# A change to a kernel

A Trainium2 kernel in raw Bass. Each change is traced through the code before it is run; then its result is given, and at the end why.

## The inputs

From the reference program:

~~~python
kernel_name = 'mk_early_fusion_d1_tok_img768_r4_2cabc1'
~~~

The reference program's inputs, by name, type and shape:

~~~text
x: float32 [8, 3, 96, 96]
txt: float32 [8, 512, 192]
L0_tok_W: float32 [192, 768]
L0_tok_b: float32 [192]
L0_attn_Wq: float32 [192, 192]
L0_attn_Wk: float32 [192, 192]
L0_attn_Wv: float32 [192, 192]
L0_attn_Wo: float32 [192, 192]
L0_attn_gammas: float32 [3]
L0_attn_gn_weight: float32 [192]
L0_attn_gn_bias: float32 [192]
L0_ffn_router_w: float32 [16, 192]
L0_ffn_w1: float32 [192, 3072]
L0_ffn_w2: float32 [3072, 192]
~~~

## The kernel

This version passes the check below. Parts that the changes do not touch are left out, as marked.

~~~python
from contextlib import ExitStack
import concourse.bass as bass
from concourse import mybir
F32 = mybir.dt.float32
F32R = mybir.dt.float32r
ALU = mybir.AluOpType
ACT = mybir.ActivationFunctionType
AX = mybir.AxisListType
P = 128
B = 8
D = 192
IMG = 36
TXT = 512
L = IMG + TXT
NT = -(-L // P)
LAST = L - (NT - 1) * P
HALF = L // 2
H = 3
HD = D // H
KT = 6
# ... lines 21 to 25 left out
WIDTH = [LX - I * P for I in range(NT)]
OFF = [sum(WIDTH[:I]) for I in range(NT)]
PW = sum(WIDTH)
E = 16
EW = [128] * 8 + [256] * 8
TILE_E = [e for e in range(E) for _ in range(EW[e] // P)]
NW = len(TILE_E)
LAST_OF = [max(k for k in range(NW) if TILE_E[k] == e) for e in range(E)]
TOPK = 8
W1_SHARE = NW * P // B
W2_PART = NW // 4
CREDIT = 1
QK_W, V_W, O_W, R_W = 512, 256, D, E
AW = QK_W + V_W + O_W + R_W
# ... lines 40 to 42 left out
def nth(b, per, k):
    return b * per + k
def early_fusion(nc, patches, txt, tok_w, tok_b, gammas, gn_w, gn_b, attn_w, w1, w2, out):
    ctx = ExitStack()
    phase_a, staging = ExitStack(), ExitStack()
    def sb(name, shape, dt=F32, scope=ctx):
        return scope.enter_context(nc.sbuf_tensor(name, shape, dt))
    def sem(name):
        return ctx.enter_context(nc.semaphore(name))
    with ctx:
        h = sb("h", [P, B, NT, D])
        ident = sb("ident", [P, P])
        ps = ctx.enter_context(nc.psum_tensor("ps", [P, 8, 512], F32))
# ... lines 56 to 62 left out
        gam = sg("gam", [P, H])
        drow = sg("drow", [P, H, DECAY_L])
        staging.close()
        w1_hi, w1_lo = sb("w1_hi", [P, 2, NW * P], F32R), sb("w1_lo", [P, 2, NW * P], F32R)
        w_raw = sb("w_raw", [P, W2_PART * 256])
        w1_raw = w_raw[:, 0:2 * W1_SHARE].rearrange("p (c n) -> p c n", c=2)
# ... lines 69 to 89 stand in the diff
        lt = sa("lt", [E, NT * P])
        ct = sa("ct", [E, NT * P])
        st6, mv, veps = sa("st6", [P, NT, 6]), sa("mv", [P, NT, 2]), sa("veps", [P, NT])
        rstd = sa("rstd", [P, NT])
        st6b, mvb, vepsb, rstdb = sa("st6b", [P, NT, 6]), sa("mvb", [P, NT, 2]), sa("vepsb", [P, NT]), sa("rstdb", [P, NT])
        nmr, nmrb = sa("nmr", [P, NT]), sa("nmrb", [P, NT])
        neg_half, zeros = sa("neg_half", [P, NT]), sa("zeros", [P, NT])
# ... lines 97 to 100 left out
        den = [sa(f"den{i}", [P, NT]) for i in range(2)]
        inv_den = [sa(f"inv_den{i}", [P, NT]) for i in range(2)]
        gst, gmv, gtot = sa("gst", [P, 2, 12]), sa("gmv", [P, 2, 2]), sa("gtot", [P, 2, 2])
        gvar, grstd = sa("gvar", [P, 2]), sa("grstd", [P, 2])
        gscale, gshift, gtmp = sa("gscale", [P, 2]), sa("gshift", [P, 2]), sa("gtmp", [P, 2])
        gsub = sa("gsub", [P, 2])
        lmax, lsub, lexp = sa("lmax", [P, NT]), sa("lsub", [P, NT, E]), sa("lexp", [P, NT, E])
# ... lines 108 to 124 stand in the diff
        comb_dram = nc.dram_tensor("comb_dram", [B, E, L], F32).ap()
        ld_aw, ld_pat, ld_gam, ld_gn = sem("ld_aw"), [sem("ld_pat0"), sem("ld_pat1")], sem("ld_gam"), sem("ld_gn")
        ld_h0, ld_h = sem("ld_h0"), sem("ld_h")
        consts = sem("consts")
        decay_built, decay_stored, ld_decay = sem("decay_built"), sem("decay_stored"), sem("ld_decay")
# ... lines 130 to 132 left out
        ln2_rstd, ln2_normed = sem("ln2_rstd"), sem("ln2_normed")
# ... lines 134 to 137 left out
        exp_done, den_ready, probs_ready = sem("exp_done"), sem("den_ready"), sem("probs_ready")
        pt_done, pt_copied = sem("pt_done"), sem("pt_copied")
        o_done, o_copied = sem("o_done"), sem("o_copied")
        gn_part, gn_sum, gn_var, gn_rstd = sem("gn_part"), sem("gn_sum"), sem("gn_var"), sem("gn_rstd")
        y_coeff, y_hi, y_lo = sem("y_coeff"), sem("y_hi"), sem("y_lo")
        wo_done, wo_added, ln2_var, xn2_ready = sem("wo_done"), sem("wo_added"), sem("ln2_var"), sem("xn2_ready")
        x2t_done, x2_hi, x2_lo, x2_stored = sem("x2t_done"), sem("x2_hi"), sem("x2_lo"), sem("x2_stored")
        lg_done, lt_copied, lgn_done, l_sub, l_exp = sem("lg_done"), sem("lt_copied"), sem("lgn_done"), sem("l_sub"), sem("l_exp")
        comb_ready, ct_done, ct_copied, ct_stored = sem("comb_ready"), sem("ct_done"), sem("ct_copied"), sem("ct_stored")
        phase = sem("phase")
        tick = {n: sem(f"tick_{n}") for n in ("dve", "pool", "pe")}
        ld_w1, ld_w2, w1_split = sem("ld_w1"), sem("ld_w2"), sem("w1_split")
        w2_hi_ready, w2_lo_ready, w2_split = sem("w2_hi_ready"), sem("w2_lo_ready"), sem("w2_split")
        ld_x2, ld_gate = sem("ld_x2"), [sem(f"ld_gate{i}") for i in range(4)]
        up_done, gelu_done, gated, act_hi_ready, act_lo_ready = sem("up_done"), sem("gelu_done"), sem("gated"), sem("act_hi_ready"), sem("act_lo_ready")
        down_done, acc_a_copied, acc_r_copied = sem("down_done"), sem("acc_a_copied"), sem("acc_r_copied")
        outt_done, out_ready, out_stored = sem("outt_done"), sem("out_ready"), sem("out_stored")
# ... lines 155 to 157 left out
        def iterations(eng, body):
            body(0, tail=False, router=False, more=True)
            body(1, tail=True, router=False, more=True)
            with eng.Fori(2, B - 1) as b:
                body(b, tail=True, router=True, more=True)
            body(B - 1, tail=True, router=True, more=False)
        def end_of_phase_a(eng):
            eng.drain().then_inc(phase, 1)
            eng.wait_ge(phase, 5)
# ... lines 167 to 169 left out
        def _(sp):
            def load_h(b0, b1, s):
                src = txt[b0:b1]
                sp.dma_start(h[IMG:P, b0:b1, 0, :], src[:, 0:P - IMG, :].rearrange("b p d -> p b d")).then_inc(s, 16)
                for I in range(1, NT - 1):
                    lo = I * P - IMG
                    sp.dma_start(h[:, b0:b1, I, :], src[:, lo:lo + P, :].rearrange("b p d -> p b d")).then_inc(s, 16)
                sp.dma_start(h[0:LAST, b0:b1, NT - 1, :], src[:, TXT - LAST:TXT, :].rearrange("b p d -> p b d")).then_inc(s, 16)
            sp.dma_start(gam[:, :], gammas.partition_broadcast(P)).then_inc(ld_gam, 16)
            for i in range(2):
                part = slice(i * KT // 2, (i + 1) * KT // 2)
                sp.dma_start(pat[:, part, :], patches[:, part, :]).then_inc(ld_pat[i], 16)
                sp.dma_start(tokw[:, part, :], tok_w[:, part, :]).then_inc(ld_pat[i], 16)
            sp.dma_start(tokb[:, :], tok_b).then_inc(ld_pat[1], 16)
            load_h(0, 1, ld_h0)
            sp.dma_start(aw_raw[:, :, :], attn_w).then_inc(ld_aw, 16)
            load_h(1, B, ld_h)
            sp.dma_start(w1_raw, w1[:, :, 0:W1_SHARE]).then_inc(ld_w1, 16)
            sp.dma_start(gnw[:, :], gn_w).then_inc(ld_gn, 16)
            sp.dma_start(gnb[:, :], gn_b).then_inc(ld_gn, 16)
            sp.wait_ge(decay_built, 1)
            sp.dma_start(decay_rows.rearrange("h (p l) -> p h l", l=DECAY_L), drow[:, :, :]).then_inc(decay_stored, 16)
# ... lines 192 to 228 stand in the diff
                    sp.wait_ge(gated, nth(b, NW, last) if e >= 4 else nth(b - 1, NW, last))
# ... lines 230 to 244 stand in the diff
            with sp.Fori(1, B) as b:
                gates(b, 0)
                store_out(b - 1)
            store_out(B - 1)
            sp.wait_ge(out_stored, 32 * B)
        @block.gpsimd
        def _(pool):
# ... lines 252 to 268 left out
            def halve_w1(b):
                pool.wait_ge(ld_w1, nth(b, 16, 16))
# ... lines 271 to 281 left out
                last.then_inc(w1_split, 1)
# ... lines 283 to 285 left out
            def gn_coefficients(t):
                pool.wait_ge(gn_var, nth(t, 1, 1))
                pool.tensor_tensor(grstd[:, :], gvar[:, :], neg_half[:, 0:2], ALU.pow)
                pool.drain()
                pool.tensor_tensor(gscale[:, :], grstd[:, :], gnw[:, :], ALU.mult)
                pool.drain()
                pool.tensor_tensor(gsub[:, :], gtot[:, :, 0], gscale[:, :], ALU.mult)
                pool.drain()
                pool.tensor_tensor(gshift[:, :], gnb[:, :], gsub[:, :], ALU.subtract).then_inc(y_coeff, 1)
# ... lines 295 to 297 left out
            def body(b, tail, router, more):
                if router:
                    second_norm(b - 2)
                if more:
                    rstd_of(b + 1, ln1_var, rstd, mv, veps, nmr, ln1_rstd)
                halve_w1(b)
                if tail:
                    gn_coefficients(b - 1)
# ... lines 306 to 313 stand in the diff
            for q in range(1, NW // W2_PART):
                part = slice(q * W2_PART, (q + 1) * W2_PART)
                src = w2_others[:, (q - 1) * W2_PART:q * W2_PART, :]
                pool.tensor_copy(w2_hi[:, part, :], src[:, :, 0:P])
                pool.tensor_copy(w2_r[:, part, :], src[:, :, P:256])
                pool.drain()
                pool.tensor_tensor(w2_lo[:, part, :], src[:, :, 0:P], w2_hi[:, part, :], ALU.subtract)
# ... lines 321 to 323 left out
        def _(sc_eng):
            a = sc_eng
            def copy(dst, src):
                return a.activation(dst, src, ACT.Copy)
            a.wait_ge(ld_aw, 16)
            copy(aw_hi[:, :, :], aw_raw[:, :, :]).then_inc(aw_hi_ready, 1)
# ... lines 330 to 332 left out
            def norm_apply(b, rs, nmean, rs_ready, dst, normed):
                a.wait_ge(rs_ready, nth(b, 1, 1))
                for I in range(NT):
                    r = rows(I)
                    last = a.activation(dst[:r, I, 0:D], tokens(h, b, I), ACT.Identity, bias=nmean[:r, I:I + 1],
                                        scale=rs[:r, I:I + 1])
                last.then_inc(normed, 1)
            def x_hi(b):
                a.wait_ge(xt_ext, nth(b, 2, 1))
                copy(xa_hi[:, :], psf[:, 0:LX]).then_inc(xt_hi, 1)
                a.wait_ge(xt_ext, nth(b, 2, 2))
                copy(xb[:, :], psf[:, 1024:1024 + LX]).then_inc(xt_hi, 1)
# ... lines 345 to 348 left out
            def qk_round(b):
                for i, (dst, bank) in enumerate(((q01_hi, 4), (k01_hi, 6), (q2, 0), (k2_hi, 2))):
                    a.wait_ge(qk_done, nth(b, 4, i + 1))
                    copy(two(dst[:, :]), halves(bank)).then_inc(qk_hi, 1)
            def v_copy(b, parts):
                for i, (bank, t0, n) in enumerate(((5, 0, 2), (4, 2, 2), (3, 4, 1))):
# ... lines 355 to 360 left out
                    copy(v[:r, t0:t0 + n, P + HD:3 * P], src[:, :, HD:256]).then_inc(v_copied, 1)
            def exps(b, hh, tiles=range(NT)):
                s = hh % 2
                if hh == 0 and not (isinstance(b, int) and b == 0):
                    a.wait_ge(pt_done, nth(b - 1, 4 * H, 4 * H))
                for I in tiles:
                    if I == 0:
                        a.wait_ge(nm_ready, nth(b, 2 * H, 2 * hh + 1))
                    elif I == 1:
                        a.wait_ge(nm_ready, nth(b, 2 * H, 2 * hh + 2))
                        a.activation(zero_score[s][:, :], nm[s][:, :], ACT.Exp)
                    r = rows(I)
                    cols = slice(OFF[I], OFF[I] + WIDTH[I])
                    last = a.activation(pr[s][:r, cols], sc[s][:r, cols], ACT.Exp, bias=nm[s][:r, I:I + 1],
                                        accum_out=row_sum[s][:r, I:I + 1])
                    if I == NT - 1:
                        last.then_inc(exp_done, 1)
            def pt_copy(b, hh, groups=(0, 1, 2, 3)):
                for g in groups:
                    a.wait_ge(pt_done, nth(b, 4 * H, 4 * hh + g + 1))
# ... lines 381 to 390 left out
            def o_copy(b, i):
                a.wait_ge(o_done, nth(b, 2, i + 1))
                if i == 0 and not (isinstance(b, int) and b == 0):
                    a.wait_ge(y_lo, nth(b - 1, 2, 1))
                tail = 64 * i
                copy(ot[:, i, 0:512], ps[:, 6, :])
                copy(ot[:, i, 512:L], ps[:, 7, tail:tail + LAST]).then_inc(o_copied, 1)
            def y_round(t):
                a.wait_ge(y_coeff, nth(t, 1, 1))
                for i, dst in enumerate((y01_hi, y2)):
                    a.activation(dst[:, :], ot[:, i, :], ACT.Identity, bias=gshift[:, i:i + 1], scale=gscale[:, i:i + 1])
                    a.activation(ot[:, i, :], ot[:, i, :], ACT.Identity, bias=gshift[:, i:i + 1],
                                 scale=gscale[:, i:i + 1]).then_inc(y_hi, 1)
            def x2_round(t):
                a.wait_ge(x2t_done, nth(t, 3, 1))
                a.wait_ge(x2_stored, CREDIT + 16 * t)
                copy(x2[:, 0, 512:L], ps[:, 4, 0:LAST])
                copy(x2[:, 2, 512:L], ps[:, 4, 64:64 + LAST]).then_inc(x2_hi, 1)
                a.wait_ge(x2t_done, nth(t, 3, 2))
                copy(x2[:, 0, 0:512], ps[:, 6, :]).then_inc(x2_hi, 1)
                a.wait_ge(x2t_done, nth(t, 3, 3))
                copy(x2[:, 2, 0:512], ps[:, 7, :]).then_inc(x2_hi, 1)
            def logits_copy(t):
                a.wait_ge(lg_done, nth(t, 1, 1))
                copy(lt[:, 0:L].rearrange("p (a n) -> p a n", a=2), ps[0:E, 6:8, 0:HALF]).then_inc(lt_copied, 1)
# ... lines 416 to 426 stand in the diff
                if tail:
                    pt_copy(t, 2, (0, 1))
                if router:
                    norm_apply(u, rstdb, nmrb, ln2_rstd, xn2, ln2_normed)
                if tail:
                    pt_copy(t, 2, (2, 3))
                exps(b, 0)
# ... lines 434 to 446 left out
                exps(b, 1, (3, 4))
                if router:
                    logits_exp(u)
                if more:
                    norm_apply(b + 1, rstd, nmr, ln1_rstd, xn, ln1_normed)
                pt_copy(b, 1, (0, 1))
                exps(b, 2, (0,))
# ... lines 454 to 479 stand in the diff
            x_hi(0)
            iterations(a, body)
            drain(B - 1, B - 2)
            end_of_phase_a(a)
            copy(w2_hi[:, 0:W2_PART, :], w2_first[:, :, 0:P])
            copy(w2_r[:, 0:W2_PART, :], w2_first[:, :, P:256]).then_inc(w2_hi_ready, 1)
            def gelu(b, k):
                a.wait_ge(up_done, nth(b, NW, k + 1))
                if k >= 3 or not isinstance(b, int) or b:
                    a.wait_ge(act_lo_ready, nth(b, NW, k - 2))
                a.activation(act[k % 3][:, :, :], ps[:, 2 * (k % 2):2 * (k % 2) + 2, 0:HALF],
                             ACT.Gelu_apprx_tanh).then_inc(gelu_done, 1)
            def act_round(b, k):
                a.wait_ge(gated, nth(b, NW, k + 1))
                if k >= 3 or not isinstance(b, int) or b:
# ... lines 495 to 513 stand in the diff
            ffn(B - 1, False)
        @block.vector
        def _(dve):
            dve.memset(drow[:, :, :], 0.0)
            dve.drain()
# ... lines 519 to 534 left out
            dve.tensor_tensor(aw_lo[:, :, :], aw_raw[:, :, :], aw_hi[:, :, :], ALU.subtract).then_inc(aw_lo_ready, 1)
# ... lines 536 to 542 left out
            def norm_join(s6, m2, ve, signal):
# ... lines 544 to 546 left out
                dve.tensor_scalar(ve[:, :], m2[:, :, 1], EPS, None, ALU.add).then_inc(signal, 1)
# ... lines 548 to 570 left out
            for I in range(NT):
                dve.memset(lower_count[:, I:I + 1], float((P - 1) * I))
                for t in (0, 1):
                    if I:
                        at = OFF[I] + WIDTH[I] - (NT - 1)
# ... lines 576 to 634 left out
            def gn_partial(t):
                dve.wait_ge(o_copied, nth(t, 2, 2))
                for i in range(2):
                    for j in range(2):
                        dve.bn_stats(gst[:, i, 6 * j:6 * j + 6], ot[:, i, j * HALF:(j + 1) * HALF])
                dve.drain()
                for i in range(2):
                    dve.bn_aggr(gmv[:, i, :], gst[:, i, :])
                dve.drain()
                dve.tensor_tensor(gtmp[:, :], gmv[:, :, 0], gmv[:, :, 0], ALU.mult)
                dve.drain()
                dve.tensor_tensor(gmv[:, :, 1], gmv[:, :, 1], gtmp[:, :], ALU.add).then_inc(gn_part, 1)
            def gn_variance(t):
                dve.wait_ge(gn_sum, nth(t, 1, 1))
                dve.tensor_copy(gtot[:, :, :], ps[:, 2, GN_AT:GN_AT + 4].rearrange("p (i k) -> p i k", i=2))
                dve.drain()
                dve.tensor_tensor(gtmp[:, :], gtot[:, :, 0], gtot[:, :, 0], ALU.mult)
                dve.drain()
                dve.tensor_tensor(gvar[:, :], gtot[:, :, 1], gtmp[:, :], ALU.subtract)
                dve.drain()
                dve.tensor_scalar(gvar[:, :], gvar[:, :], 0.0, EPS, ALU.max, ALU.add).then_inc(gn_var, 1)
# ... lines 656 to 659 left out
            def add_attention(t):
                for i, (bank, t0, n) in enumerate(((4, 0, 2), (5, 2, 2), (7, 4, 1))):
                    r = P if n == 2 else LAST
                    dve.wait_ge(wo_done, nth(t, 3, i + 1))
                    dst = h[:r, bass.ds(t, 1), t0:t0 + n, :].rearrange("p a t d -> p (a t) d")
                    src = ps[:r, bank, 0:256 * n].rearrange("p (t d) -> p t d", t=n)[:, :, 0:D]
                    dve.tensor_tensor(dst, src, dst, ALU.add).then_inc(wo_added, 1)
                dve.drain()
            def x2_rest(t):
                dve.wait_ge(x2_hi, nth(t, 3, 1))
                sub(x2[:, 1, 512:L], ps[:, 4, 0:LAST], x2[:, 0, 512:L])
                sub(x2[HD:P, 2, 512:L], ps[HD:P, 4, 64:64 + LAST], x2[HD:P, 2, 512:L]).then_inc(x2_lo, 1)
                dve.wait_ge(x2_hi, nth(t, 3, 2))
                sub(x2[:, 1, 0:512], ps[:, 6, :], x2[:, 0, 0:512]).then_inc(x2_lo, 1)
                dve.wait_ge(x2_hi, nth(t, 3, 3))
                sub(x2[HD:P, 2, 0:512], ps[HD:P, 7, :], x2[HD:P, 2, 0:512]).then_inc(x2_lo, 1)
            def wide(ap, n):
                return ap.unsqueeze(2).broadcast_to([P, NT, n])
            def router_shift(t):
# ... lines 679 to 682 left out
                dve.tensor_tensor(lsub[:, :, :], logits, wide(lmax[:, :], E), ALU.subtract).then_inc(l_sub, 1)
            def router_choose(t):
# ... lines 685 to 698 left out
                dve.tensor_tensor(comb[:, :, :], chosen[:, :, :], wide(tinv[:, :], E), ALU.mult).then_inc(comb_ready, 1)
            def body(b, tail, router, more):
# ... lines 701 to 725 left out
                if tail:
                    gn_variance(t)
                apply_decay(b, 2)
                if router:
                    router_choose(u)
                if tail:
                    y_rest(t)
# ... lines 733 to 749 stand in the diff
                router_shift(t)
                router_choose(t)
            x_ext(0)
            x_lo(0)
            iterations(dve, body)
            drain(B - 1, B - 2)
            end_of_phase_a(dve)
            dve.wait_ge(w2_hi_ready, 1)
            sub(w2_lo[:, 0:W2_PART, :], w2_first[:, :, 0:P], w2_hi[:, 0:W2_PART, :])
            sub(w2_r[:, 0:W2_PART, HD:P], w2_first[:, :, P + HD:256], w2_r[:, 0:W2_PART, HD:P]).then_inc(w2_lo_ready, 1)
            def weigh(b, k):
                e = TILE_E[k]
                dve.wait_ge(gelu_done, nth(b, NW, k + 1))
                dve.wait_ge(ld_gate[e % 4], 16 * (b * (E // 4) + e // 4 + 1))
                dve.tensor_tensor(act[k % 3][:, :, :], act[k % 3][:, :, :], gate[e % 4][:, :, :],
                                  ALU.mult).then_inc(gated, 1)
            def act_rest(b, k):
# ... lines 767 to 799 stand in the diff
            ffn(B - 1, False)
        @block.tensor
        def _(pe):
            def mm(dst, w, x, start, stop):
# ... lines 804 to 818 left out
            for b in range(B):
                at = (b % 2) * D
# ... lines 821 to 826 left out
            def x_transpose(b):
                pe.wait_ge(xn_ready, nth(b, 1, 1))
                if not isinstance(b, int) or b:
                    pe.wait_ge(decayed, nth(b - 1, NT * H, NT * H))
                for c in range(2):
                    for I in range(NT):
                        r = rows(I)
                        bank, at = (2 * c, I * P) if I < NT - 1 else (2 * c + 1, 0)
                        last = pe.transpose(ps[:, bank, at:at + r], xn[:r, I, c * P:(c + 1) * P], ident[:r, :r])
                    last.then_inc(xt_done, 1)
            def qk(b, tail, router):
                for tile, bank in ((0, 4), (1, 6), (2, 0), (3, 2)):
                    if bank == 4:
                        pe.wait_ge(xt_lo, nth(b, 2, 2))
                        if router:
                            pe.wait_ge(wo_added, nth(b - 2, 3, 3))
                    if bank == 6 and tail:
                        pe.wait_ge(o_copied, nth(b - 1, 2, 1))
# ... lines 845 to 850 left out
            def values(b, tail, router, parts):
                ah, al, bh, bl = weights(QK_W, QK_W + V_W)
                for I in parts:
                    if I == 0:
                        if tail:
                            pe.wait_ge(pt_copied, nth(b - 1, 4 * H, 4 * H))
# ... lines 857 to 860 left out
                    if I == NT - 1:
                        pe.wait_ge(decayed, nth(b, NT * H, 2 * NT))
                    r = P if I < NT - 1 else KEY_LAST
                    c = slice(I * P, I * P + r)
                    bank, at = (5 - I // 2, (I % 2) * 256) if I < NT - 1 else (3, 0)
# ... lines 866 to 869 left out
            def scores(b, hh, tail, router):
# ... lines 871 to 876 left out
                for I in range(NT):
                    if hh == 0 and I < 2:
                        pe.wait_ge(qk_lo, nth(b, 4, 3 + I))
                    elif hh and I in (0, 1, 2):
                        k = (hh - 1) * NT + (1, 2, NT)[I]
                        pe.wait_ge(decayed, nth(b, NT * H, k))
# ... lines 883 to 890 left out
                    if I == 0:
                        parts = [(ps[:, 0, 0:HALF], 0, HALF), (ps[:, 1, 0:HALF], HALF, L)]
                    elif I == 1:
                        parts = [(ps[:, 2, 0:n], P, L)]
                    else:
                        parts = [(ps[:r, 3, S_AT[I]:S_AT[I] + n], I * P, L)]
# ... lines 897 to 900 left out
            def gn_sums(t, head, router):
                if head:
                    pe.wait_ge(decayed, nth(t + 1, NT * H, NT + 2))
                if router:
                    pe.wait_ge(l_sub, nth(t - 1, 1, 1))
                pe.wait_ge(gn_part, nth(t, 1, 1))
                mm(ps[:, 2, GN_AT:GN_AT + 4], head_mean[:, :], gmv[:, :, :].rearrange("p i k -> p (i k)"), True, True).then_inc(gn_sum, 1)
            def project(t, head, router):
                b = t + 1
                ah, al, bh, bl = weights(QK_W + V_W, QK_W + V_W + O_W)
                pe.wait_ge(y_lo, nth(t, 2, 2))
# ... lines 912 to 923 stand in the diff
                    last = series(ps[:r, bank, at:at + D],
                                  [(y01_hi[:, c], ah), (y01_hi[:, c], al), (y01_lo[:, c], ah), (y2[:, c], bh), (y2[:, c], bl)])
                    if I in (1, 3, 4):
                        last.then_inc(wo_done, 1)
            def probs_transpose(b, hh, groups=(0, 1, 2, 3)):
                s = hh % 2
                def tile(dst, I, J):
                    n = P if J < NT - 1 else KEY_LAST
                    r, at = rows(I), OFF[I] + (J - I) * P
                    return pe.transpose(dst, pr[s][:r, at:at + n], ident[:r, :r])
                for g in groups:
                    if g == 0:
                        pe.wait_ge(probs_ready, nth(b, H, hh + 1))
# ... lines 937 to 942 left out
                    elif g == 2:
                        pe.wait_ge(pt_copied, nth(b, 4 * H, 4 * hh + 1))
                        for I in range(4):
                            last = tile(ps[:, 5, I * P:(I + 1) * P], I, 3)
                    else:
                        pe.wait_ge(pt_copied, nth(b, 4 * H, 4 * hh + 2))
# ... lines 949 to 952 left out
            def attend(b, hh):
                first, last_head = hh != 1, hh != 0
                tail = 64 if hh == 2 else 0
                cols = slice(hh * P, (hh + 1) * P)
                pe.wait_ge(pt_copied, nth(b, 4 * H, 4 * hh + 2))
                mm(ps[:, 6, :], v[:KEY_LAST, 4, cols], pt[:KEY_LAST, 0, :], first, False)
                mm(ps[:, 7, tail:tail + LAST], v[:KEY_LAST, 4, cols], pt[:KEY_LAST, 1, 0:LAST], first, last_head)
                mm(ps[:, 6, 0:3 * P], v[:, 2, cols], pt[:, 1, 64:64 + 3 * P], False, False)
                pe.wait_ge(pt_copied, nth(b, 4 * H, 4 * hh + 3))
                mm(ps[:, 6, :], v[:, 3, cols], pt[:, 2, :], False, False)
                pe.wait_ge(pt_copied, nth(b, 4 * H, 4 * hh + 4))
                mm(ps[:, 6, 0:2 * P], v[:, 1, cols], pt[:, 3, 0:2 * P], False, False)
                last = mm(ps[:, 6, 0:P], v[:, 0, cols], pt[:, 3, 2 * P:3 * P], False, last_head)
                if last_head:
                    last.then_inc(o_done, 1)
# ... lines 968 to 985 left out
            def logits_transpose(u, head):
                pe.wait_ge(lt_copied, nth(u, 1, 1))
                if head:
                    pe.wait_ge(decayed, nth(u + 2, NT * H, NT + 2))
                apart(pe, "pe")
                for I in range(NT):
# ... lines 992 to 1003 stand in the diff
                t, u = b - 1, b - 2
                qk(b, tail, router)
                if tail:
                    pe.wait_ge(qk_lo, nth(b, 4, 1))
                    probs_transpose(t, 2, (0, 1))
                scores(b, 0, tail, router)
                if tail:
# ... lines 1011 to 1014 left out
                if router:
                    pe.wait_ge(o_copied, nth(t, 2, 2))
                    pe.wait_ge(pt_copied, nth(t, 4 * H, 4 * H))
# ... lines 1018 to 1027 left out
                if tail and not router:
                    pe.wait_ge(o_copied, nth(t, 2, 2))
                attend(b, 0)
                if tail:
                    gn_sums(t, True, router)
                pe.wait_ge(pt_copied, nth(b, 4 * H, 4))
                probs_transpose(b, 1, (0, 1))
                scores(b, 2, tail, router)
                probs_transpose(b, 1, (2, 3))
                attend(b, 1)
# ... lines 1038 to 1097 stand in the diff
            def ffn(b, more):
                for k in range(NW):
                    if 2 <= k < NW - 2:
                        up(b, k + 2)
                    elif k >= NW - 2 and more:
# ... lines 1103 to 1109 stand in the diff
                    r = rows(I)
                    bank, at = (4, I * P) if I < NT - 1 else (5, 0)
                    pe.transpose(ps[:r, bank, at:at + P], out_a[:, I * P:I * P + r], ident[:, :])
# ... lines 1113 to 1118 stand in the diff
            ffn(0, True)
            with pe.Fori(1, B - 1) as b:
                ffn(b, True)
            ffn(B - 1, False)
LG_AT = L - P
GN_AT = LG_AT + NT * E
S_AT = {2: 0, 3: L - 2 * P, 4: (L - 2 * P) + (L - 3 * P)}
def _stack(np, wt):
    return np.ascontiguousarray(np.stack([wt[0:128], np.concatenate([wt[128:192], wt[128:192]])], axis=1))
def kernel(x, txt, L0_tok_W, L0_tok_b, L0_attn_Wq, L0_attn_Wk, L0_attn_Wv, L0_attn_Wo, L0_attn_gammas,
# ... lines 1129 to 1137 left out
    w2 = f(L0_ffn_w2).reshape(NW, P, D).transpose(1, 0, 2)
# ... lines 1139 to 1159 left out
~~~

## The check

Each version is built for the chip and then run in the instruction-level simulator with its race detector on. The run must end, and the outputs must be finite and agree with the reference within bounds. A version can fail by a data race, a semaphore race, a deadlock, NaN or inf, wrong values, a read of memory that it has not written, or a refusal by the build. The simulator fills memory that was never written with NaN and refuses most reads of bytes that still belong to an earlier tile.

## Change 1, to the kernel above

~~~diff
--- before.py
+++ after.py
@@ -69,21 +69,23 @@
         w2_first = w_raw[:, :].rearrange("p (k n) -> p k n", k=W2_PART)
         def sa(name, shape, dt=F32):
             return sb(name, shape, dt, phase_a)
-        aw_hi, aw_lo = sa("aw_hi", [P, 2, AW], F32R), sa("aw_lo", [P, 2, AW], F32R)
         decay = sa("decay", [P, H, L])
-        head_mean = sa("head_mean", [P, P])
-        gnw, gnb = sa("gnw", [P, 2]), sa("gnb", [P, 2])
-        lower_count = sa("lower_count", [P, NT])
-        xn, xn2 = sa("xn", [P, NT, 256]), sa("xn2", [P, NT, 256])
+        xn = sa("xn", [P, NT, 256])
         xa_hi, xa_lo, xb = sa("xa_hi", [P, LX], F32R), sa("xa_lo", [P, LX], F32R), sa("xb", [P, LX], F32R)
         q01_hi, q01_lo = sa("q01_hi", [P, L], F32R), sa("q01_lo", [P, L], F32R)
         k01_hi, k01_lo = sa("k01_hi", [P, L], F32R), sa("k01_lo", [P, L], F32R)
         q2 = sa("q2", [P, L], F32R)
         k2_hi, k2_lo = sa("k2_hi", [P, L], F32R), sa("k2_lo", [P, L], F32R)
+        sc = [sa(f"sc{i}", [P, PW]) for i in range(2)]
+        pr1 = sa("pr1", [P, PW])
         v = sa("v", [P, NT, 3 * P])
-        sc = [sa(f"sc{i}", [P, PW]) for i in range(2)]
-        pr = [sa(f"pr{i}", [P, PW]) for i in range(2)]
         pt = sa("pt", [P, 4, 512])
+        pr = [sa("pr0", [P, PW]), pr1]
+        aw_hi, aw_lo = sa("aw_hi", [P, 2, AW], F32R), sa("aw_lo", [P, 2, AW], F32R)
+        head_mean = sa("head_mean", [P, P])
+        gnw, gnb = sa("gnw", [P, 2]), sa("gnb", [P, 2])
+        lower_count = sa("lower_count", [P, NT])
+        xn2 = sa("xn2", [P, NT, 256])
         ot = sa("ot", [P, 2, L])
         y01_hi, y01_lo, y2 = sa("y01_hi", [P, L], F32R), sa("y01_lo", [P, L], F32R), sa("y2", [P, L], F32R)
         x2 = sa("x2", [P, 3, L], F32R)
@@ -108,17 +110,17 @@
         top, left = sa("top", [P, NT, TOPK]), sa("left", [P, NT, E])
         chosen, tsum, tinv, comb = sa("chosen", [P, NT, E]), sa("tsum", [P, NT]), sa("tinv", [P, NT]), sa("comb", [P, NT, E])
         phase_a.close()
-        w2_hi, w2_lo = sb("w2_hi", [P, NW, P], F32R), sb("w2_lo", [P, NW, P], F32R)
-        w2_r = sb("w2_r", [P, NW, P], F32R)
         w2_staging = ExitStack()
         sb("x2_first", [P, B - 3, 3, L], F32, w2_staging)
         w2_others = sb("w2_others", [P, NW - W2_PART, 256], F32, w2_staging)
         w2_staging.close()
         x2_all = sb("x2_all", [P, B, 3, L], F32R)
+        gate = [sb(f"gate{i}", [P, 2, HALF]) for i in range(4)]
         act = [sb(f"act{i}", [P, 2, HALF]) for i in range(3)]
         act_hi = [sb(f"act_hi{i}", [P, 2, HALF], F32R) for i in range(3)]
         act_lo = [sb(f"act_lo{i}", [P, 2, HALF], F32R) for i in range(3)]
-        gate = [sb(f"gate{i}", [P, 2, HALF]) for i in range(4)]
+        w2_hi, w2_lo = sb("w2_hi", [P, NW, P], F32R), sb("w2_lo", [P, NW, P], F32R)
+        w2_r = sb("w2_r", [P, NW, P], F32R)
         out_a, out_r, out_t = sb("out_a", [P, L]), sb("out_r", [P, L]), sb("out_t", [P, NT, HD])
         decay_rows = nc.dram_tensor("decay_rows", [H, P * DECAY_L], F32).ap()
         x2_dram = nc.dram_tensor("x2_dram", [B, P, 3 * L], F32).ap()
@@ -192,37 +194,47 @@
             sp.wait_ge(decay_stored, 16)
             shifted = decay_rows[:, 127:127 + P * (DECAY_L - 1)].rearrange("h (p l) -> p h l", l=DECAY_L - 1)
             sp.dma_start(decay[:, :, :], shifted[:, :, 0:L]).then_inc(ld_decay, 16)
-            def store_routed(u):
+            def store_x2(u):
                 sp.wait_ge(x2_lo, nth(u, 3, 3))
                 sp.dma_start(x2_dram[bass.ds(u, 1), :, :].rearrange("a p n -> p (a n)"),
                              x2[:, :, :].rearrange("p c n -> p (c n)").bitcast(F32)).then_inc(x2_stored, 16)
+            def store_ct(u):
                 sp.wait_ge(ct_copied, CREDIT + nth(u, 1, 1))
                 sp.dma_start(comb_dram[bass.ds(u, 1), :, :].rearrange("a e n -> e (a n)"),
                              ct[:, 0:L]).then_inc(ct_stored, 16)
-            def body(b, tail, router, more):
-                sp.wait_ge(w1_split, nth(b, 1, 1))
-                if more:
-                    sp.dma_start(w1_raw, w1[:, :, bass.ds((b + 1) * W1_SHARE, W1_SHARE)]).then_inc(ld_w1, 16)
-                else:
-                    sp.dma_start(w2_first, w2[:, 0:W2_PART, :]).then_inc(ld_w2, 16)
-                if router:
-                    store_routed(b - 2)
-            iterations(sp, body)
-            store_routed(B - 2)
-            store_routed(B - 1)
-            sp.wait_ge(x2_stored, CREDIT + 16 * B)
-            sp.wait_ge(ct_stored, CREDIT + 16 * B)
-            sp.wait_ge(ld_w2, 16)
-            end_of_phase_a(sp)
             def load_x2(b):
                 if b:
                     sp.wait_ge(ld_x2, 16 * b)
                 sp.dma_start(x2_all[:, b, :, :].bitcast(F32), x2_dram[b].rearrange("p (c n) -> p c n", c=3)).then_inc(ld_x2, 16)
+            def body(b, tail, router, more):
+                sp.wait_ge(w1_split, nth(b, 1, 1))
+                if more:
+                    sp.dma_start(w1_raw, w1[:, :, bass.ds((b + 1) * W1_SHARE, W1_SHARE)]).then_inc(ld_w1, 16)
+                else:
+                    sp.dma_start(w2_first, w2[:, 0:W2_PART, :]).then_inc(ld_w2, 16)
+                if router:
+                    store_x2(b - 2)
+                    store_ct(b - 2)
+            iterations(sp, body)
+            sp.wait_ge(exp_done, nth(B - 1, H, H))
+            sp.wait_ge(o_done, nth(B - 1, 2, 1))
+            sp.wait_ge(x2_stored, CREDIT + 16 * (B - 2))
             load_x2(0)
+            sp.wait_ge(ld_w2, 16)
+            sp.dma_start(w2_others[:, :, :], w2[:, W2_PART:NW, :]).then_inc(ld_w2, 16)
+            load_x2(1)
+            sp.wait_ge(o_done, nth(B - 1, 2, 2))
+            sp.wait_ge(ct_stored, CREDIT + 16 * (B - 2))
             for e in range(4):
                 sp.dma_start(gate[e][:, :, :].rearrange("p a n -> p (a n)"),
                              comb_dram[0, e, :].partition_broadcast(P)).then_inc(ld_gate[e], 16)
-            sp.dma_start(w2_others[:, :, :], w2[:, W2_PART:NW, :]).then_inc(ld_w2, 16)
+            for b in range(2, B - 3):
+                load_x2(b)
+            store_x2(B - 2)
+            store_ct(B - 2)
+            store_x2(B - 1)
+            store_ct(B - 1)
+            end_of_phase_a(sp)
             def gates(b, first, end=E):
                 for e in range(first, end):
                     last = LAST_OF[(e - 4) % E] + 1
@@ -230,15 +242,14 @@
                     src = comb_dram[bass.ds(b, 1), e, :].rearrange("a n -> (a n)").partition_broadcast(P)
                     sp.dma_start(gate[e % 4][:, :, :].rearrange("p a n -> p (a n)"), src).then_inc(ld_gate[e % 4], 16)
             def store_out(b):
-                sp.wait_ge(out_ready, nth(b, 1, 1))
+                sp.wait_ge(out_ready, nth(b, 2, 2))
                 dst = out[bass.ds(b, 1), :, :].rearrange("a n d -> (a n) d")
                 src = h[:, bass.ds(b, 1), :, :].rearrange("p a t d -> p (a t) d")
                 sp.dma_start(dst[0:(NT - 1) * P, :].rearrange("(t p) d -> p t d", p=P), src[:, 0:NT - 1, :]).then_inc(out_stored, 16)
                 sp.dma_start(dst[(NT - 1) * P:L, :], src[0:LAST, NT - 1, :]).then_inc(out_stored, 16)
-            for b in range(1, B - 3):
-                gates(0, 2 * b + 2, 2 * b + 4)
-                load_x2(b)
-            gates(0, 2 * (B - 3) + 2)
+            gates(0, 4)
+            sp.wait_ge(x2_stored, CREDIT + 16 * B)
+            sp.wait_ge(ct_stored, CREDIT + 16 * B)
             sp.wait_ge(w2_split, NW // W2_PART - 1)
             for b in range(B - 3, B):
                 load_x2(b)
@@ -306,8 +317,8 @@
                 if more:
                     twice(b + 1, ln1_normed, xn, xn_ready)
             iterations(pool, body)
+            gn_coefficients(B - 1)
             second_norm(B - 2)
-            gn_coefficients(B - 1)
             second_norm(B - 1)
             end_of_phase_a(pool)
             pool.wait_ge(ld_w2, 32)
@@ -416,11 +427,11 @@
             def logits_exp(t):
                 a.wait_ge(l_sub, nth(t, 1, 1))
                 a.activation(lexp[:, :, :], lsub[:, :, :], ACT.Exp).then_inc(l_exp, 1)
-            def comb_copy(t):
+            def comb_copy(t, bank):
                 a.wait_ge(ct_done, nth(t, 1, 1))
                 a.wait_ge(ct_stored, CREDIT + 16 * t)
-                copy(ct[:, 0:512], ps[0:E, 6, :])
-                copy(ct[:, 512:NT * P], ps[0:E, 7, 0:P]).then_inc(ct_copied, 1)
+                copy(ct[:, 0:512], ps[0:E, bank, :])
+                copy(ct[:, 512:NT * P], ps[0:E, bank + 1, 0:P]).then_inc(ct_copied, 1)
             def body(b, tail, router, more):
                 t, u = b - 1, b - 2
                 qk_round(b)
@@ -454,26 +465,29 @@
                 pt_copy(b, 1, (2, 3))
                 if tail:
                     y_round(t)
+                if not more:
+                    exps(b, 2, (1, 2, 3, 4))
                 o_copy(b, 0)
                 if more:
                     x_hi(b + 1)
                 if router:
-                    comb_copy(u)
-                exps(b, 2, (1, 2, 3, 4))
+                    comb_copy(u, 6)
+                if more:
+                    exps(b, 2, (1, 2, 3, 4))
             def drain(t, u):
                 pt_copy(t, 2)
+                o_copy(t, 1)
+                y_round(t)
                 norm_apply(u, rstdb, nmrb, ln2_rstd, xn2, ln2_normed)
-                o_copy(t, 1)
                 x2_round(u)
-                y_round(t)
+                norm_apply(t, rstdb, nmrb, ln2_rstd, xn2, ln2_normed)
                 logits_copy(u)
                 logits_exp(u)
-                norm_apply(t, rstdb, nmrb, ln2_rstd, xn2, ln2_normed)
-                comb_copy(u)
                 x2_round(t)
                 logits_copy(t)
+                comb_copy(u, 4)
                 logits_exp(t)
-                comb_copy(t)
+                comb_copy(t, 6)
             for s in (x2_stored, ct_stored, ct_copied):
                 a.sem_inc(s, CREDIT)
             norm_apply(0, rstd, nmr, ln1_rstd, xn, ln1_normed)
@@ -495,19 +509,20 @@
                     a.wait_ge(down_done, nth(b, NW, k - 2))
                 copy(act_hi[k % 3][:, :, :], act[k % 3][:, :, :]).then_inc(act_hi_ready, 1)
             def ffn(b, more):
-                gelu(b, 1)
                 for k in range(1, NW - 1):
                     gelu(b, k + 1)
                     act_round(b, k)
                 if more:
                     gelu(b + 1, 0)
                 act_round(b, NW - 1)
+                if more:
+                    act_round(b + 1, 0)
+                    gelu(b + 1, 1)
                 a.wait_ge(down_done, nth(b, NW, NW))
                 copy(out_a[:, :].rearrange("p (a n) -> p a n", a=2), ps[:, 4:6, 0:HALF]).then_inc(acc_a_copied, 1)
-                if more:
-                    act_round(b + 1, 0)
             gelu(0, 0)
             act_round(0, 0)
+            gelu(0, 1)
             ffn(0, True)
             with a.Fori(1, B - 1) as b:
                 ffn(b, True)
@@ -733,17 +748,19 @@
                 if more:
                     x_ext(b + 1)
                     x_lo(b + 1)
-                if tail:
+                if tail and more:
                     add_attention(t)
                 normalise(b, 2)
             def drain(t, u):
+                gn_partial(t)
+                add_attention(u)
+                gn_variance(t)
                 norm_stats(u, st6b, mvb, vepsb, ln2_var)
-                gn_partial(t)
-                x2_rest(u)
-                gn_variance(t)
                 y_rest(t)
                 add_attention(t)
+                dve.wait_ge(ln2_rstd, nth(u, 1, 1))
                 norm_stats(t, st6b, mvb, vepsb, ln2_var)
+                x2_rest(u)
                 router_shift(u)
                 router_choose(u)
                 x2_rest(t)
@@ -767,33 +784,36 @@
                 dve.wait_ge(act_hi_ready, nth(b, NW, k + 1))
                 sub(act_lo[k % 3][:, :, :], act[k % 3][:, :, :], act_hi[k % 3][:, :, :]).then_inc(act_lo_ready, 1)
             def ffn(b, more):
-                weigh(b, 1)
                 for k in range(1, NW - 1):
                     weigh(b, k + 1)
                     act_rest(b, k)
                 if more:
                     weigh(b + 1, 0)
                 act_rest(b, NW - 1)
+                if more:
+                    act_rest(b + 1, 0)
                 dve.wait_ge(down_done, nth(b, NW, NW))
                 dve.tensor_copy(out_r[:, :].rearrange("p (a n) -> p a n", a=2), ps[:, 6:8, 0:HALF]).then_inc(acc_r_copied, 1)
                 if more:
-                    act_rest(b + 1, 0)
+                    weigh(b + 1, 1)
                 dve.wait_ge(outt_done, nth(b, 1, 1))
                 groups = []
-                for r, t0, n, bank_a, bank_r in ((P, 0, NT - 1, 4, 6), (LAST, NT - 1, 1, 5, 7)):
+                for r, t0, n, bank in ((P, 0, NT - 1, 4), (LAST, NT - 1, 1, 5)):
                     hb = h[:r, bass.ds(b, 1), t0:t0 + n, :].rearrange("p a t d -> p (a t) d")
-                    main = ps[:r, bank_a, 0:P * n].rearrange("p (t d) -> p t d", t=n)
-                    rest = ps[:r, bank_r, 0:P * n].rearrange("p (t d) -> p t d", t=n)
-                    part = out_t[:r, t0:t0 + n, :]
-                    groups.append((hb, rest, part))
+                    main = ps[:r, bank, 0:P * n].rearrange("p (t d) -> p t d", t=n)
+                    rest = ps[:r, bank + 2, 0:P * n].rearrange("p (t d) -> p t d", t=n)
+                    groups.append((hb, rest, out_t[:r, t0:t0 + n, :]))
+                    last = dve.tensor_tensor(hb[:, :, 0:P], main, hb[:, :, 0:P], ALU.add)
+                last.then_inc(out_ready, 1)
+                for hb, rest, part in groups:
                     dve.tensor_tensor(part, rest[:, :, HD:P], hb[:, :, P:D], ALU.add)
-                    dve.tensor_tensor(hb[:, :, 0:P], main, hb[:, :, 0:P], ALU.add)
                 dve.drain()
                 for hb, rest, part in groups:
                     last = dve.tensor_tensor(hb[:, :, P:D], rest[:, :, 0:HD], part, ALU.add)
                 last.then_inc(out_ready, 1)
             weigh(0, 0)
             act_rest(0, 0)
+            weigh(0, 1)
             ffn(0, True)
             with dve.Fori(1, B - 1) as b:
                 ffn(b, True)
@@ -912,12 +932,12 @@
                 if head:
                     pe.wait_ge(pt_copied, nth(b, 4 * H, 8))
                 for I in range(NT):
-                    if I == NT - 1 and not head:
-                        pe.wait_ge(lt_copied, nth(t - 1, 1, 1))
-                    elif I == NT - 1 and router:
+                    if I == NT - 1 and head and router:
                         pe.wait_ge(ct_copied, CREDIT + nth(b - 2, 1, 1))
+                    elif I == NT - 1 and head:
+                        pe.wait_ge(o_copied, nth(b, 2, 1))
                     elif I == NT - 1:
-                        pe.wait_ge(o_copied, nth(b, 2, 1))
+                        pe.wait_ge(o_copied, nth(B - 1, 2, 2))
                     r = rows(I)
                     c = slice(I * P, I * P + r)
                     bank, at = (4 + I // 2, (I % 2) * 256) if I < NT - 1 else (7, 0)
@@ -992,12 +1012,12 @@
                     at = LG_AT + I * E
                     last = pe.transpose(ps[:, 2, at:at + E], lt[:, I * P:(I + 1) * P], ident[0:E, 0:E])
                 last.then_inc(lgn_done, 1)
-            def comb_transpose(u, head):
+            def comb_transpose(u, head, first):
                 pe.wait_ge(comb_ready, nth(u, 1, 1))
                 if head:
                     pe.wait_ge(o_copied, nth(u + 2, 2, 1))
                 for I in range(NT):
-                    bank, at = (6, I * P) if I < NT - 1 else (7, 0)
+                    bank, at = (first, I * P) if I < NT - 1 else (first + 1, 0)
                     last = pe.transpose(ps[0:E, bank, at:at + P], comb[:, I, :], ident[:, :])
                 last.then_inc(ct_done, 1)
             def body(b, tail, router, more):
@@ -1038,60 +1058,64 @@
                 if more:
                     x_transpose(b + 1)
                 if router:
-                    comb_transpose(u, True)
-                if tail:
+                    comb_transpose(u, True, 6)
+                if tail and more:
                     project(t, True, router)
             def drain(t, u):
+                probs_transpose(t, 2)
+                pe.wait_ge(ct_copied, CREDIT + nth(u - 1, 1, 1))
+                attend(t, 2)
+                project(u, False, True)
+                gn_sums(t, False, False)
                 pe.wait_ge(wo_added, nth(u, 3, 3))
-                probs_transpose(t, 2)
-                attend(t, 2)
-                pe.wait_ge(o_copied, nth(t, 2, 2))
+                project(t, False, True)
+                pe.wait_ge(wo_added, nth(t, 3, 3))
                 x2_transpose(u)
-                gn_sums(t, False, False)
                 logits(u)
-                project(t, False, True)
                 pe.wait_ge(gn_var, nth(t, 1, 1))
                 logits_transpose(u, False)
-                pe.wait_ge(wo_added, nth(t, 3, 3))
-                comb_transpose(u, False)
-                pe.wait_ge(ct_copied, CREDIT + nth(u, 1, 1))
                 x2_transpose(t)
                 logits(t)
+                comb_transpose(u, False, 4)
                 pe.wait_ge(l_sub, nth(u, 1, 1))
                 logits_transpose(t, False)
-                comb_transpose(t, False)
+                comb_transpose(t, False, 6)
             x_transpose(0)
             iterations(pe, body)
             drain(B - 1, B - 2)
             end_of_phase_a(pe)
             pe.wait_ge(w1_split, B)
-            def up(b, k):
-                if k == 0:
+            def up(b, k, parts=(0, 1)):
+                if k == 0 and 0 in parts:
                     pe.wait_ge(ld_x2, 16 * (b + 1))
                 if k >= 2 or not isinstance(b, int) or b:
                     pe.wait_ge(gelu_done, nth(b, NW, k - 1))
                 w = slice(k * P, (k + 1) * P)
-                for n in range(2):
+                for n in parts:
                     def x(c):
                         return x2_all[:, bass.ds(b, 1), c, n * HALF:(n + 1) * HALF].rearrange("p a n -> p (a n)")
                     last = series(ps[:, 2 * (k % 2) + n, 0:HALF],
                                   [(w1_hi[:, 0, w], x(0)), (w1_lo[:, 0, w], x(0)), (w1_hi[:, 0, w], x(1)),
                                    (w1_hi[:, 1, w], x(2)), (w1_lo[:, 1, w], x(2))])
-                last.then_inc(up_done, 1)
+                if 1 in parts:
+                    last.then_inc(up_done, 1)
             def down(b, k):
                 pe.wait_ge(act_lo_ready, nth(b, NW, k + 1))
                 if isinstance(b, int) and b == 0 and k == 0:
                     pe.wait_ge(w2_lo_ready, 1)
                 elif isinstance(b, int) and b == 0 and k % W2_PART == 0:
                     pe.wait_ge(w2_split, k // W2_PART)
-                if k == 0 and (not isinstance(b, int) or b):
-                    pe.wait_ge(out_ready, nth(b - 1, 1, 1))
                 first, last_k = k == 0, k == NW - 1
                 hi, lo = act_hi[k % 3], act_lo[k % 3]
+                if k == 0 and (not isinstance(b, int) or b):
+                    pe.wait_ge(out_ready, nth(b - 1, 2, 1))
                 for n in range(2):
                     mm(ps[:, 4 + n, 0:HALF], w2_hi[:, k, :], hi[:, n, :], first, False)
                     mm(ps[:, 4 + n, 0:HALF], w2_lo[:, k, :], hi[:, n, :], False, False)
                     mm(ps[:, 4 + n, 0:HALF], w2_hi[:, k, :], lo[:, n, :], False, last_k)
+                if k == 0 and (not isinstance(b, int) or b):
+                    pe.wait_ge(out_ready, nth(b - 1, 2, 2))
+                for n in range(2):
                     mm(ps[:, 6 + n, 0:HALF], w2_r[:, k, :], hi[:, n, :], first, False)
                     last = mm(ps[:, 6 + n, 0:HALF], w2_r[:, k, :], lo[:, n, :], False, last_k)
                 last.then_inc(down_done, 1)
@@ -1103,7 +1127,7 @@
                         up(b + 1, k + 2 - NW)
                     down(b, k)
                 if more:
-                    up(b + 1, 2)
+                    up(b + 1, 2, (0,))
                 pe.wait_ge(acc_a_copied, nth(b, 1, 1))
                 pe.wait_ge(acc_r_copied, nth(b, 1, 1))
                 for I in range(NT):
@@ -1113,6 +1137,7 @@
                     last = pe.transpose(ps[:r, bank + 2, at:at + P], out_r[:, I * P:I * P + r], ident[:, :])
                 last.then_inc(outt_done, 1)
                 if more:
+                    up(b + 1, 2, (1,))
                     up(b + 1, 3)
             for k in range(4):
                 up(0, k)
~~~

### Trace

1. The hunks in order.
   - Layout: phase A tensors are reordered. `gate` follows `x2_all`; `w2_hi`, `w2_lo` and `w2_r` move behind `act_lo`.
   - SP: `store_routed` is split. `load_x2(0..4)`, `w2_others` and four gates are issued before `end_of_phase_a`. The full waits on `x2_stored` and `ct_stored` move behind it and behind `gates(0, 4)`. `store_out` waits on a doubled `out_ready`.
   - Pool: `gn_coefficients(B - 1)` comes first.
   - ACT: `comb_copy` takes a bank, the last body's exps move, and drain and `ffn` are reordered.
   - DVE: the last `add_attention` moves into drain, a `ln2_rstd` wait is added, and `ffn` signals `out_ready` twice.
   - PE: the `project` waits change, `comb_transpose` takes a bank, drain is reordered, and `up` is split by `parts`; `down` has two `out_ready` waits.

2. Early loads against phase A tensors, in words per partition. `LX` is left out; `OFF[I] + WIDTH[I] - (NT - 1)` suggests 552, so `PW` = 1480.
   - `decay` is 0..1644, `xn` ends at 2924, the `xa`/`xb` group at 4580, and q/k at 8416.
   - `sc` ends at 11376, `pr1` at 12856, `v` at 14776, `pt` at 16824 and `pr0` at 18304.
   - `x2_all[:, 0]` is 0..1644, exactly `decay`. Its last use precedes the final exps, and SP waits `exp_done` 24.
   - `x2_all[:, 1..4]` ends at 8220, inside xn/xa/q/k. Their last PE reads precede `o_done` 15.
   - `w2_others` is 8220..12828, over q/k, `sc` and `pr1`. `attend(7, 1)` finishing means `pr1` was read.
   - Gates are 13152..15344, over `v` and `pt`. `o_done` 16 ends those reads.
   - The DRAM sources are batches 0..4, with stores 0..5 waited by `CREDIT + 16 * (B - 2)` = 97. These early writes close on that reading of `LX`.

3. Last body, b = 7. Can the moved exps starve? They need `nm_ready` for head 2, hence `scores(7, 2)`, which PE issues before `attend(7, 1)`. The printed DVE order has `apply_decay(b, 2)` before `y_rest(6)`, and `y_round(6)` is already issued. Nothing printed in that chain needs `o_copy(7, 0)`.

4. PE drain and PSUM.
   - Before `attend(7, 2)` writes banks 6 and 7, `ct_copied` 7 ends `comb_copy(5, 6)`.
   - Does `o_copy(7, 1)` overwrite `ot` while `y_rest(6)` reads it, now that `project(6)` comes later? PE first waits `probs_ready` 24, and DVE's `normalise(7, 2)` follows `y_rest(6)`; this closes.
   - `project(6)` uses banks 4, 5, 7; all probabilities were copied inside `attend`, and bank 7 waits `o_copied` 16.
   - `project(7)` follows `wo_added` 21, and `x2_transpose(6)` follows `wo_added` 24.
   - `y_round(7)` needs `y_coeff(7)`, produced through `gn_sums` behind `project(6)`, so `y01_hi` and `y2` are free.
   - `comb_transpose(6, False, 4)` uses banks 4 and 5. Bank 5 ended with `add_attention(7)`. Bank 4 depends on `logits(7)` having its x2 parts; its waits are left out.
   - `comb_transpose(7, False, 6)` follows `lt_copied` 8.

5. Other drain hazards.
   - `norm_apply(7)` overwrites `xn2` after ACT's `x2_round(6)` has waited for all of `x2t_done(6)`.
   - `norm_stats(7)` overwrites `mvb` after the new `ln2_rstd` wait.
   - `router_choose(7)` needs `logits_exp(7)`, which ACT issues behind `comb_copy(6, 4)`, hence behind `ct_done(6)`.
   - Does SP block ACT? `x2_round(7)` wants `x2_stored` 113, supplied by `store_x2(6)`, which SP issues before waiting for `ct_copied`. `comb_copy(7)` wants `ct_stored` 113, supplied by `store_ct(6)`. No cycle.

6. FFN.
   - At the edge from b to b + 1, `gelu(b+1, 1)` waits `act_lo_ready` 24b+23, the last use of `act[1]`. `act_round(b+1, 0)` waits `down_done` 24b+22, the last use of `act_hi[0]`.
   - `up(b+1, 2, (0,))` writes bank 0 after gelu tile 0, while `gelu(b+1, 1)` reads banks 2 and 3. `up_done` still counts once per tile.
   - PE awaits `acc_a_copied`; ACT's predecessors need `up(b+1, 1)` and `weigh(b+1, 0)`, both already issued.
   - `out_ready` reads 2b+1 when banks 4, 5 are read and 2b+2 for 6, 7. `down(b+1, 0)` waits 2b+1 and 2b+2 in those places; `store_out` waits 2b+2. Balanced.

7. SP's tail before the phase change is now `store_x2(B - 1)`, `store_ct(B - 1)`, `end_of_phase_a(sp)`. The removed waits `sp.wait_ge(x2_stored, CREDIT + 16 * B)` = 129 and the matching `ct_stored` wait stood there. `end_of_phase_a` prints `eng.drain().then_inc(phase, 1)` and `eng.wait_ge(phase, 5)`. Does that prove the last stores have read their source? The Trainium skill's page on DMA says the transfers run on separate engines and the ordering available is the completion semaphore's full count. The waits left in phase A stop at 113: `x2_round(7)` and `comb_copy(7)`. Nothing printed waits for 129 before `phase` reaches 5.

8. Does anything reuse `x2` or `ct` after the phase?
   - Phase A continues from 18304, on step 2's reading of `LX`: `aw` 3904 gives 22208, `head_mean` 22336, `gnw`/`gnb`/`lower_count` 22345, `xn2` 23625, `ot` 24721, y tensors 26365. `x2` is 26365..28009, `lt` to 28649, `ct` to 29289.
   - Phase B: 13152 + 2192 = 15344; `act`, `act_hi`, `act_lo` add 3 * 1644, giving 20276. `w2_hi` ends at 23348, `w2_lo` at 26420, and `w2_r` is 26420..29492.
   - `w2_r[:, 0:6]` is 26420..27188, which overlaps `x2`. A few words of padding, or `LX` = 548 (`x2` at 26293), leave the overlap. `ct` overlaps later `w2_r` tiles.

9. Writers: ACT, directly after `end_of_phase_a(a)`, runs `copy(w2_r[:, 0:W2_PART, :], ...)` over the source of `store_x2(7)`. Pool later writes `w2_r` part 3 over `ct`. Pool's `ld_w2` 32 concerns another transfer. SP's relocated waits signal neither engine. The `ct` store is issued immediately before SP enters the phase barrier, so it can still be in flight; the x2 store is likewise unordered with ACT's copy.

10. Weighing: semaphore counts, PSUM banks and early loads hold up. The fault is the missing completion wait for batch 7's stores before their SBUF source is reused by `w2_r`. Phase A values are finite and no wait cycle appears, so the forecast is a race report between those DMA reads and phase B writes. The remaining doubt is whether the left-out lines or the drain cover outstanding DMAs.

Verdict before the run: it fails with a data race (chance of passing: 12 in 100).

### Result

The version failed with a data race.

~~~text
RaceCondition: Single-core race (core 0)
WRITE(w2_r) without proper synchronization with prior op READ(x2) that updates x2_stored to 129, but this WRITE only waited on x2_stored >= 113. The prior op is SDMA packets on HWDGE queue of SP (qSPDynamicHW) engines 0,1,2,3,4,5,6,7,8,9,10,11,12,13,14,15 (#54 on engine 0).
Prior Instruction I-144 :  SP DMACopy wait:S[x2_lo]>=24 out=[dt.float32@x2_dram_set+1473024:[[1644, 128], [1, 1644]]] in=[dt.float32@x2_set:[[1644, 128], [1, 1644]]] queue=qSPDynamicHW mode=Copy oob_is_err=True cce_op=AluOpType.bypass single_packet=False ant_dge_precooked=True  update:S[x2_stored]+=16
Current Instruction I-1167 : ACT Activation out=[dt.float32r@w2_r_set:[[3072, 128], [1, 768]]] in=[dt.float32@w_raw_set+128:[[1536, 128], [256, 6], [1, 128]], 0, 1, 0] func=ActivationFunctionType.Copy  update:S[w2_hi_ready]++1
~~~

## Trying a fix

Steps 7 to 9 of the trace found this fault. `READ(x2)` updating `x2_stored` to 129 is `store_x2(B - 1)`; ACT's I-1167 writes `w2_r` tiles 0 to 5 with only 113 waited. Both moved waits must return before `end_of_phase_a(sp)`, covering `ct` too.

~~~diff
--- before.py
+++ after.py
@@ -235,4 +235,6 @@
             store_x2(B - 1)
             store_ct(B - 1)
+            sp.wait_ge(x2_stored, CREDIT + 16 * B)
+            sp.wait_ge(ct_stored, CREDIT + 16 * B)
             end_of_phase_a(sp)
             def gates(b, first, end=E):
@@ -249,6 +251,4 @@
                 sp.dma_start(dst[(NT - 1) * P:L, :], src[0:LAST, NT - 1, :]).then_inc(out_stored, 16)
             gates(0, 4)
-            sp.wait_ge(x2_stored, CREDIT + 16 * B)
-            sp.wait_ge(ct_stored, CREDIT + 16 * B)
             sp.wait_ge(w2_split, NW // W2_PART - 1)
             for b in range(B - 3, B):
~~~

SP now sees 129 on `x2_stored` and `ct_stored` before it raises `phase`, so ACT, DVE and Pool write `w2_r` only after both sources were read. The stores need nothing from phase B, so no wait cycle arises, and no count or address changes. The early loads, the new layout and the drain order remain. The doubt left is a second fault in the FFN hunks, which the stopped run may not have reached; their counts traced cleanly. Chance of passing: 88 in 100.

The patched version passed the check.

The pass confirms that full counts before the barrier close the reported race, and that no later fault stops this run; the patched version was not run on a chip. The patch cures the fault. It gives up only the overlap of the last two stores with the start of phase B, keeping the early loads, layout and drain order. No run tested the `ct` half alone. Waits for the same full counts on ACT and Pool, each ahead of its first write of `w2_r`, would also order those writes; that was not run.

## Why change 1 failed

The deciding rule is on the Trainium skill's DMA page: only the full completion count shows that a transfer has finished. Before the change, SP waited for that count of both stores ahead of `end_of_phase_a(sp)`, so the barrier passed it on to every engine. A chip has no other ordering here, so it could store corrupted `x2` for batch 7. Whether its timing would expose this was not run.

The trace in hindsight. The forecast was right, by the real cause. Step 7 decided it by asking whether `phase` proves completion; steps 8 and 9 found the overlap and the ACT writer.

One number does not follow from step 2's layout. Step 8 says "`LX` = 548 (`x2` at 26293)". With 548, the three `LX` tensors lose 12 words and the four `PW` tensors lose 20 each, 92 in all, so `x2` would start at 26273. The overlap remains.

Step 2's layout rests on a guessed `LX`, and step 4 left bank 4 to lines left out. The first result settles that neither left-out lines nor the drain order the `x2` store before ACT's write. The second hazard, `ct` under later `w2_r` tiles, was not reported; the patched version does not have it, because SP waits for the full count of `ct_stored` before the barrier.

To carry over. When a change moves DMA completion waits past a phase barrier or reorders overlaid buffers, find which next-phase tensor covers each last store's source. Check that the store's full count is waited for before each engine's first write of that tensor there, for example by an engine that then signals the barrier or by each writer itself.
